# A change to a kernel

A Trainium2 kernel in raw Bass. Each change is traced through the code before it is run; then its result is given, and at the end why.

## The inputs

From the reference program:

~~~python
kernel_name = 'mk_seq_postln_d1_jaxref_r8_8416f4'
_drawn_inputs = setup_inputs
def setup_inputs(seed: int=0):
    np.random.seed(seed)
    _w = jnp.asarray
    def _L0_attn_setup():
        import jax, jax.numpy as jnp
        import numpy as np
        INFTY_APPROX = 1e+30
        ROTARY_BASE = 10000.0
        D_HEAD = 128
        def rope(x, base=ROTARY_BASE):
            *_, length, width = x.shape
            half = width // 2
            positions = jnp.arange(length)[:, None].astype(jnp.float32)
            ang_freqs = jnp.power(base, -jnp.arange(half) / half)[None, :]
            radians = positions * ang_freqs
            cos = jnp.cos(radians).astype(x.dtype)[None, None]
            sin = jnp.sin(radians).astype(x.dtype)[None, None]
            even, odd = jnp.split(x, 2, axis=-1)
            return jnp.concatenate([even * cos - odd * sin, even * sin + odd * cos], axis=-1)
        key = jax.random.key(seed)
        ks = jax.random.split(key, 5)
        B, T, M, H, D = (2, 256, 128, 8, D_HEAD)
        x = jax.random.normal(ks[0], (B, T, M), dtype=jnp.float32)
        scale = M ** (-0.5)
        wq = jax.random.normal(ks[1], (M, H, D), dtype=jnp.float32) * scale
        wk = jax.random.normal(ks[2], (M, H, D), dtype=jnp.float32) * scale
        wv = jax.random.normal(ks[3], (M, H, D), dtype=jnp.float32) * scale
        wo = jax.random.normal(ks[4], (H, D, M), dtype=jnp.float32) * scale
        return {'x': x, 'wq': wq, 'wk': wk, 'wv': wv, 'wo': wo}
    _L0_attn_in = _L0_attn_setup()
    def _L0_ffn_setup():
        import jax, jax.numpy as jnp
        import numpy as np
        EPS = 1e-12
        def rms_norm(t, gamma):
            n = jnp.maximum(jnp.linalg.norm(t, axis=-1, keepdims=True), EPS)
            scale = jnp.sqrt(jnp.asarray(t.shape[-1], t.dtype))
            return t / n * scale * gamma
        key = jax.random.key(seed)
        ks = jax.random.split(key, 4)
        b, s, d = (4, 512, 128)
        e, t = (8, 64)
        hidden = 4 * d
        return {'x': jax.random.normal(ks[0], (b, s, d), dtype=jnp.float32), 'gamma_x': jnp.ones((d,), dtype=jnp.float32), 'gamma_slot': jnp.ones((d,), dtype=jnp.float32), 'slot_embeds': jax.random.normal(ks[1], (e, t, d), dtype=jnp.float32), 'w1': jax.random.normal(ks[2], (d, hidden), dtype=jnp.float32) * (1.0 / np.sqrt(d)), 'w2': jax.random.normal(ks[3], (hidden, d), dtype=jnp.float32) * (1.0 / np.sqrt(hidden))}
    _L0_ffn_in = _L0_ffn_setup()
    _d = {'L0_attn_x': _L0_attn_in['x'], 'L0_attn_wq': _L0_attn_in['wq'], 'L0_attn_wk': _L0_attn_in['wk'], 'L0_attn_wv': _L0_attn_in['wv'], 'L0_attn_wo': _L0_attn_in['wo'], 'L0_ffn_gamma_x': _L0_ffn_in['gamma_x'], 'L0_ffn_gamma_slot': _L0_ffn_in['gamma_slot'], 'L0_ffn_slot_embeds': _L0_ffn_in['slot_embeds'], 'L0_ffn_w1': _L0_ffn_in['w1'], 'L0_ffn_w2': _L0_ffn_in['w2']}
    _x0 = _d['L0_attn_x']
    _d['L0_attn_x'] = jax.random.normal(jax.random.fold_in(jax.random.key(seed), 1), (8, 1024, 128), dtype=_x0.dtype)
    del _x0
    return _d
def setup_inputs(seed=0):
    import zlib
    import numpy as np
    out = dict(_drawn_inputs(seed))
    spreads = {'L0_ffn_gamma_x': (1.0, 0.2), 'L0_ffn_gamma_slot': (1.0, 0.2)}
    factors = {}
    for name, (base, spread) in spreads.items():
        noise = np.random.default_rng([zlib.crc32(name.encode()), seed]).standard_normal(out[name].shape)
        drawn = base * np.exp(spread * noise) if base else spread * noise
        out[name] = jnp.asarray(drawn.astype(out[name].dtype))
    for name, factor in factors.items():
        out[name] = (out[name] * factor).astype(out[name].dtype)
    return out
~~~

## The kernel

This version passes the check below. Parts that the changes do not touch are left out, as marked.

~~~python
from contextlib import ExitStack
import numpy as np
import concourse.bass as bass
from concourse import mybir
P = 128
BANK = 512
ALU = mybir.AluOpType
ACT = mybir.ActivationFunctionType
AX = mybir.AxisListType
F32 = mybir.dt.float32
F32R = mybir.dt.float32r
BF16 = mybir.dt.bfloat16
# ... lines 13 to 19 stand in the diff
    def sb(self, name, shape, dt):
        return self.ctx.enter_context(self.nc.sbuf_tensor(name, shape, dt))
    def ps(self, name, shape):
        return self.ctx.enter_context(self.nc.psum_tensor(name, shape, F32))
    def sem(self, name):
        return self.ctx.enter_context(self.nc.semaphore(name))
def matmul_split(pe, out, stat_hi, stat_lo, mov_hi, mov_lo, start, stop):
    pe.matmul(out, stat_hi, mov_hi, start=start, stop=False, skip_group_check=True)
    pe.matmul(out, stat_hi, mov_lo, start=False, stop=False, skip_group_check=True)
    return pe.matmul(out, stat_lo, mov_hi, start=False, stop=stop, skip_group_check=True)
def wait_apart(eng, sem, value, ticks):
    eng.wait_ge(sem, value)
    eng.sem_inc(ticks, 1)
def f32(ap):
    return ap.bitcast(F32)
def prepare_block(nc, x, wq, wk, wv, wo, w_split, x_split):
    B, T, M = x.shape
    H = wq.shape[1]
    NT = T // P
    with ExitStack() as ctx:
# ... lines 40 to 48 stand in the diff
        ident_made = s.sem("ident_made0")
# ... lines 50 to 58 stand in the diff
        @block.sync
        def _(sp):
            for i, w in enumerate((wq, wk, wv)):
                sp.dma_start(w_raw[:, i, :], w.rearrange("m h d -> m (h d)")).then_inc(w_landed, 16)
# ... lines 63 to 71 stand in the diff
            pool.wait_ge(ident_made, 1)
            pool.affine_select(out=ident[:, :], in_=ident[:, :], compare_op=ALU.not_equal, fill=1.0,
                               base=0, pattern=[[-1, P]], channel_multiplier=1).then_inc(ident_made, 1)
        @block.scalar
        def _(act):
            def load(b):
                act.dma_start(x_row[:, b % 2, :, :],
                              x[b, :, :].rearrange("(t p) m -> p t m", p=P)).then_inc(x_landed[b % 2], 16)
            load(0)
            load(1)
            act.wait_ge(wv_turned, 1)
            act.activation(wv_t[:, :, :], ps_w[:, 0, :].rearrange("p (h m) -> p h m", h=H),
                           ACT.Copy).then_inc(wv_copied, 1)
            for b in range(B):
                act.wait_ge(x_turned, b + 1)
# ... lines 87 to 100 stand in the diff
            for i, (hi, lo, scale) in enumerate(((WQ_HI, WQ_LO, 1.0 / P), (WK_HI, WK_LO, 1.0))):
                raw = w_raw[:, i, :].rearrange("p (h d) -> p h d", h=H)
                dve.tensor_scalar(w_out[:, :, hi, :], raw, scale, None, ALU.mult).then_inc(qk_split, 1)
                dve.wait_ge(qk_split, 2 * i + 1)
# ... lines 105 to 118 stand in the diff
            pe.wait_ge(ident_made, 2)
            pe.wait_ge(w_landed, 64)
            for h in range(H):
                last = pe.transpose(ps_w[:, 0, h * P:(h + 1) * P], w_raw[:, 2, h * P:(h + 1) * P], ident[:, :])
            last.then_inc(wv_turned, 1)
            pe.wait_ge(wv_copied, 1)
            for h in range(H):
                last = pe.matmul(ps_w[:, 1, h * P:(h + 1) * P], wv_t[:, h, :],
                                 w_raw[:, 3, h * P:(h + 1) * P], start=True, stop=True)
            last.then_inc(wvo_made, 1)
# ... lines 129 to 135 stand in the diff
def rope_tables(T, D):
    half = D // 2
    freq = np.power(np.float32(ROTARY_BASE), -np.arange(half, dtype=np.float32) / np.float32(half))
    ang = (np.arange(T, dtype=np.float32)[:, None] * freq.astype(np.float32)[None, :]).T
    cos, sin = np.cos(ang).astype(np.float32), np.sin(ang).astype(np.float32)
    return np.concatenate([cos, cos]), np.concatenate([-sin, sin])
SLOT_TILES = ((7,), (6,), (5,), (4,), (3, 2), (1, 0))
TILES = (7, 6, 5, 4, 3, 2, 1, 0)
TURN_BANKS = tuple(
    [(s, [(t, 0, 4)]) if half == 0 else (s, [(t, 4, t + 1)])
# ... lines 146 to 153 stand in the diff
    assert NT == 8 and H % 2 == 0
    width = {t: P * (t + 1) for t in TILES}
    p_at, at = {}, 0
    for t in TILES:
        p_at[t] = at
        at += width[t]
    stat_col = {t: i for i, t in enumerate(TILES)}
# ... lines 161 to 174 stand in the diff
        inv = s.sb("inv", [P, 2, NT], F32)
        ident = s.sb("ident1", [P, P], F32)
        ident_b = s.sb("ident_b", [P, P], BF16)
        mask_b = s.sb("mask_b", [P, P], BF16)
        zeros_b = s.sb("zeros_b", [P, BANK], BF16)
        ps_slot = s.ps("ps_slot", [P, 2, T])
        ps_turn = s.ps("ps_turn", [P, 2, BANK])
# ... lines 182 to 245 stand in the diff
            pool.memset(ident_b[:, :], 0.0).then_inc(consts, 1)
            pool.memset(mask_b[:, :], 0.0).then_inc(consts, 1)
            pool.memset(zeros_b[:, :], 0.0).then_inc(consts, 1)
            pool.memset(y_out[:, :], 0.0).then_inc(y_free, 1)
            pool.wait_ge(consts, 4)
            for m in (ident, ident_b):
                pool.affine_select(out=m[:, :], in_=m[:, :], compare_op=ALU.not_equal, fill=1.0,
# ... lines 253 to 255 left out
            def rotate(which, count):
                pool.wait_ge(rot_mul, count * 2)
                pool.tensor_tensor(unrot[which][:, :], unrot[which][:, :], swapped[which][:, :],
                                   ALU.add).then_inc(rot_sum, 1)
            def norm(head_no, par, slot_no):
                wait_apart(pool, inverted, head_no * 6 + slot_no + 1, ticks)
# ... lines 262 to 267 left out
            def head(head_no, par):
                norm(head_no, par, 0)
                norm(head_no, par, 1)
                norm(head_no, par, 2)
                norm(head_no, par, 3)
                rotate(0, head_no * 2 + 3)
                norm(head_no, par, 4)
                norm(head_no, par, 5)
                rotate(1, head_no * 2 + 4)
            with pool.Fori(0, B) as b:
                with pool.Fori(0, H // 2) as pair:
                    for par in range(2):
                        head(b * H + pair * 2 + par, par)
# ... lines 281 to 339 stand in the diff
                    for par in range(2):
                        head(b * H + pair * 2 + par, par)
                act.wait_ge(pv_done, b * H + H)
# ... lines 343 to 354 stand in the diff
                    dve.tensor_reduce(neg_max[:, par, c:c + 1], slot(fill, par)[:, i * BANK:i * BANK + width[t]],
                                      AX.X, ALU.max, negate=True).then_inc(maxed, 1)
            def invert(head_no, par, slot_no):
                dve.wait_ge(exped, head_no * 6 + slot_no + 1)
# ... lines 359 to 391 stand in the diff
                nxt = 1 - par
                rowmax(head_no, par, 0)
# ... lines 394 to 453 stand in the diff
                        out = slot(fill, par)[:, i * BANK + c0:i * BANK + c0 + n]
                        pe.matmul(out, q[:, 0, rows], k[:, 0, c0:c0 + n], start=True, stop=False,
                                  skip_group_check=True)
                        if c0 + n == width[t]:
                            pe.matmul(out[:, n - P:n], ident_b[:, :], mask_b[:, :], start=False, stop=False,
                                      skip_group_check=True)
                        pe.matmul(out, q[:, 0, rows], k[:, 1, c0:c0 + n], start=False, stop=False,
                                  skip_group_check=True)
                        last = pe.matmul(out, q[:, 1, rows], k[:, 0, c0:c0 + n], start=False, stop=True,
                                         skip_group_check=True)
                last.then_inc(filled, 1)
            def turn(head_no, par, slot_no):
                c = max(stat_col[t] for t in SLOT_TILES[slot_no])
                pe.wait_ge(normed, head_no * NT + c + 1)
# ... lines 468 to 474 stand in the diff
                            last = pe.transpose(ps_turn[:, bank, at:at + P],
# ... lines 476 to 527 stand in the diff
                    loads = b * (H // 2) + pair
                    head(heads, 0, loads * 32 + 32)
                    head(heads + 1, 1, loads * 32 + 64)
                pe.wait_ge(y_copied, b + 1)
                zero_y()
def ffn_block(nc, x, y_t, gamma_x, gamma_slot, slots, w1, w2, out):
    B, T, D = x.shape
    N = slots.shape[0] * slots.shape[1]
    F = w1.shape[1]
    NT, NC, FC = T // P, N // P, F // P
    assert D == P and N == BANK and F == BANK and NT == 8 and B % 2 == 0
    with ExitStack() as ctx:
# ... lines 540 to 567 left out
        inv = s.sb("inv1", [P, 4 + NT], F32)
# ... lines 569 to 582 left out
        w_landed, in_landed = s.sem("w_landed1"), s.sem("in_landed_f")
        consts, setup, se_norm = s.sem("consts1"), s.sem("setup"), s.sem("se_norm")
        ticks, dve_ticks = s.sem("ticks1"), s.sem("dve_ticks")
        filled, turned = s.sem("filled1"), s.sem("turned1")
# ... lines 587 to 590 left out
        turn_lo, zt_lo, z_lo = s.sem("turn_lo1"), s.sem("zt_lo"), s.sem("z_lo")
        slot_in_hi, slot_in_lo = s.sem("slot_in_hi"), s.sem("slot_in_lo")
        hid_lo, proc_lo = s.sem("hid_lo"), s.sem("proc_lo")
        exped, turn_hi = s.sem("exped1"), s.sem("turn_hi1")
# ... lines 595 to 600 left out
        FILLS = 14
        F_ROWS = (3, 4, 5, 6, 7, 8, 9, 10)
        F_H01, F_H23, F_A1, F_OUT, F_BACK, F_A2 = range(11, 17)
        def slot(fill):
            return ps_slot[:, (fill - 1) % 2, :]
# ... lines 606 to 609 left out
        def turn_view(bank_no, part):
            src = ps_turn[:, bank_no % 2, :].rearrange("p (j c) -> p j c", c=P)
# ... lines 612 to 618 left out
        def _(sp):
            def load(b):
                sp.dma_start(y_in[:, :], y_t[b, :, :]).then_inc(in_landed, 16)
                sp.dma_start(x_row[:, :, :], x[b, :, :].rearrange("(t p) m -> p t m", p=P)).then_inc(in_landed, 16)
            sp.dma_start(gammas[:, 0:1], gamma_x.rearrange("(p a) -> p a", a=1)).then_inc(w_landed, 16)
            sp.dma_start(gammas[:, 1:2], gamma_slot.rearrange("(p a) -> p a", a=1)).then_inc(w_landed, 16)
            sp.dma_start(se_raw[:, :, :], slots.rearrange("e t d -> (e t) d").rearrange("(c p) d -> p c d", p=P))\
              .then_inc(w_landed, 16)
            load(0)
            sp.dma_start(w1_raw[:, :], w1).then_inc(w_landed, 16)
            sp.dma_start(w2_raw[:, :, :], w2.rearrange("(c p) d -> p c d", p=P)).then_inc(w_landed, 16)
            def batch(b, ahead):
                if ahead:
                    sp.wait_ge(added, b * 2 + 1)
                    load(b + 1)
                sp.wait_ge(out_made, b * NT + NT)
# ... lines 635 to 639 left out
            sp.wait_ge(out_free, 16 * B + 1)
        @block.gpsimd
        def _(pool):
# ... lines 643 to 648 left out
            class Steps:
                at = 0
            def step(ins, base):
                Steps.at += 1
                ins.then_inc(ln_step, 1)
                wait_apart(pool, ln_step, base + Steps.at, ticks)
# ... lines 655 to 672 left out
            def norm_rows(b, i):
                wait_apart(pool, inverted, b * 12 + i + 1, ticks)
                _, row = row_tile(i, 1)
                pool.tensor_scalar(row, row, inv[:, i:i + 1], 1.0, ALU.mult, ALU.mult).then_inc(normed, 1)
# ... lines 677 to 687 left out
            def batch(b, par, ahead):
# ... lines 689 to 706 left out
        def _(act):
            def exp(b, k):
                for i in ROW_SLOTS[k]:
                    act.wait_ge(maxed, b * 12 + i + 1)
                    src, row = row_tile(i, F_ROWS[k])
                    last = act.activation(row, src, ACT.Exp, bias=neg_max[:, i:i + 1], accum_out=sums[:, i:i + 1])
                last.then_inc(exped, 1)
            def split_turn(b, bank_no):
                act.wait_ge(turned, b * 16 + bank_no + 2)
                dst, src = turn_view(bank_no, 0)
# ... lines 717 to 725 left out
            def batch(b, ahead):
# ... lines 727 to 748 left out
                for c in range(FC):
                    fill = (F_H01, F_H23)[c // 2]
# ... lines 751 to 770 left out
        def _(dve):
# ... lines 772 to 807 left out
            def rowmax(b, k):
                dve.wait_ge(filled, b * FILLS + F_ROWS[k])
                for i in ROW_SLOTS[k]:
                    src, _ = row_tile(i, F_ROWS[k])
                    dve.tensor_reduce(neg_max[:, i:i + 1], src, AX.X, ALU.max, negate=True).then_inc(maxed, 1)
            def invert(b, k):
                dve.wait_ge(exped, b * 8 + k + 1)
                for i in ROW_SLOTS[k]:
                    dve.reciprocal(inv[:, i:i + 1], sums[:, i:i + 1]).then_inc(inverted, 1)
            def split_turn(b, bank_no):
                dve.wait_ge(turn_hi, b * 16 + bank_no + 1)
                dst, src = turn_view(bank_no, 1)
                dve.tensor_tensor(dst, src, f32(turn_view(bank_no, 0)[0]), ALU.subtract).then_inc(turn_lo, 1)
            dve.wait_ge(in_landed, 32)
# ... lines 822 to 824 left out
            def batch(b, par, ahead):
# ... lines 826 to 829 left out
                for k in range(2, 8):
# ... lines 831 to 834 left out
                    if k == 6:
# ... lines 836 to 839 left out
                        dve.scalar_tensor_tensor(slot_in[:, 1, :], ps_acc[:, 0, :], gammas[:, 0:1],
                                                 f32(slot_in[:, 0, :]), ALU.mult, ALU.subtract).then_inc(slot_in_lo, 1)
                split_turn(b, 12)
                split_turn(b, 13)
                for c in range(FC):
                    dve.wait_ge(hid_hi, b * FC + c + 1)
                    dve.tensor_tensor(hid_s[:, 1, c, :], hid[:, c, :], f32(hid_s[:, 0, c, :]),
                                      ALU.subtract).then_inc(hid_lo, 1)
                split_turn(b, 14)
                split_turn(b, 15)
                if ahead:
                    dve.wait_ge(in_landed, b * 32 + 64)
                    add_stats(b * FILLS + F_A1, F_A1, x_row, res, 0, b * 2 + 2, stats_b)
                dve.wait_ge(proc_hi, b + 1)
                dve.tensor_tensor(proc[:, 1, :], ps_acc[:, 1, :], f32(proc[:, 0, :]), ALU.subtract).then_inc(proc_lo, 1)
# ... lines 855 to 865 left out
        def _(pe):
            pe.wait_ge(consts, 3)
            def transposes(src, fill):
                for t in range(NT):
                    last = pe.transpose(slot(fill)[:, t * P:(t + 1) * P], src(t), ident[:, :])
                last.then_inc(filled, 1)
            def rows(k):
                for i in ROW_SLOTS[k]:
                    dst, _ = row_tile(i, F_ROWS[k])
                    if i < 4:
                        own = slice(i * P, (i + 1) * P)
                        for c in range(2):
                            cols = slice(c * BANK, (c + 1) * BANK)
# ... lines 879 to 884 left out
                last.then_inc(filled, 1)
            def turn(b, k):
                for n, i in enumerate(ROW_SLOTS[k]):
                    pe.wait_ge(normed, b * 12 + i + 1)
                    _, row = row_tile(i, 1)
                    for half in range(len(ROW_SLOTS[k]) % 2 + 1):
                        bank_no = 2 * k + n + half
                        pe.wait_ge(turn_lo, b * 16 + bank_no + 1)
# ... lines 893 to 896 left out
            pe.wait_ge(in_landed, 32)
# ... lines 898 to 904 left out
            def batch(b, ahead):
# ... lines 906 to 910 left out
                for k in range(2, 6):
                    pe.wait_ge(exped, b * 8 + k - 1)
                    rows(k)
                    turn(b, k - 1)
                pe.wait_ge(turn_lo, b * 16 + 8 + 2)
# ... lines 916 to 920 left out
                for k in range(6, 8):
                    pe.wait_ge(exped, b * 8 + k - 1)
                    rows(k)
                    turn(b, k - 1)
                for c in range(FC):
                    fill = (F_H01, F_H23)[c // 2]
                    if c % 2 == 0:
                        pe.wait_ge(exped, b * 8 + 7 + c // 2)
# ... lines 929 to 934 left out
                    if c % 2 == 1:
                        last.then_inc(filled, 1)
                turn(b, 7)
                if ahead:
                    pe.wait_ge(in_landed, b * 32 + 64)
# ... lines 940 to 949 left out
                pe.wait_ge(turn_lo, b * 16 + 16 + 2)
                pe.wait_ge(gelued, b * FC + FC)
                for h in range(2):
                    cols = slice(h * BANK, (h + 1) * BANK)
# ... lines 954 to 957 left out
                last.then_inc(filled, 1)
# ... lines 959 to 965 left out
            with pe.Fori(0, B - 1) as b:
                batch(b, True)
            batch(B - 1, False)
# ... lines 969 to 976 stand in the diff
    ffn_block(nc, x, y_t, gamma_x, gamma_slot, slots, w1, w2, out)
_INS = ["L0_attn_x", "L0_attn_wq", "L0_attn_wk", "L0_attn_wv", "L0_attn_wo", "L0_ffn_gamma_x",
        "L0_ffn_gamma_slot", "L0_ffn_slot_embeds", "L0_ffn_w1", "L0_ffn_w2"]
def kernel(**inputs):
# ... lines 981 to 983 left out
    arrays = {f"in_{name}": np.ascontiguousarray(inputs[name]) for name in _INS}
# ... lines 985 to 992 left out
~~~

## The check

Each version is built for the chip and then run in the instruction-level simulator with its race detector on. The run must end, and the outputs must be finite and agree with the reference within bounds. A version can fail by a data race, a semaphore race, a deadlock, NaN or inf, wrong values, a read of memory that it has not written, or a refusal by the build. The simulator fills memory that was never written with NaN and refuses most reads of bytes that still belong to an earlier tile.

## Change 1, to the kernel above

~~~diff
--- before.py
+++ after.py
@@ -13,7 +13,10 @@
 ROTARY_BASE = 10000.0
 MASKED = -1e30
 LN_EPS = 1e-5
-WQ_HI, WQ_LO, WK_HI, WK_LO, WVO_HI, WVO_LO = range(6)
+WQ_HI, WQ_LO, WK_HI, WK_LO, WVO = range(5)
+NW = 5
+X_HI, X_LO, X_WHOLE = range(3)
+NX = 3
 class Scope:
     def __init__(self, nc, ctx):
         self.nc, self.ctx = nc, ctx
@@ -40,9 +43,11 @@
         s = Scope(nc, ctx)
         w_raw = s.sb("w_raw", [P, 4, H * P], F32)
         wv_t = s.sb("wv_t", [P, H, P], F32)
-        w_out = s.sb("w_out", [P, H, 6, P], F32R)
+        w_out = s.sb("w_out", [P, H, 4, P], F32R)
+        wvo = s.sb("wvo", [P, H, P], F32)
         x_row = s.sb("x_row", [P, 2, NT, M], F32)
         x_out = s.sb("x_out", [P, 2, 2, T], F32R)
+        x_whole = s.sb("x_whole", [P, 2, T], F32)
         ident = s.sb("ident0", [P, P], F32)
         ps_w = s.ps("ps_w", [P, 2, H * P])
         ps_x = s.ps("ps_x", [P, 2, T])
@@ -50,9 +55,9 @@
         w_landed = s.sem("w_landed")
         qk_split = s.sem("qk_split")
         wv_turned, wv_copied = s.sem("wv_turned"), s.sem("wv_copied")
-        wvo_made, wvo_copied, wvo_split = s.sem("wvo_made"), s.sem("wvo_copied"), s.sem("wvo_split")
+        wvo_made, wvo_copied = s.sem("wvo_made"), s.sem("wvo_copied")
         x_landed = [s.sem(f"x_landed{i}") for i in range(2)]
-        x_turned, x_hi, x_lo = s.sem("x_turned"), s.sem("x_hi"), s.sem("x_lo")
+        x_turned, x_hi, x_lo, x_copied = s.sem("x_turned"), s.sem("x_hi"), s.sem("x_lo"), s.sem("x_copied")
         x_stored = [s.sem(f"x_stored{i}") for i in range(2)]
         w_stored = s.sem("w_stored")
         block = ctx.enter_context(nc.Block())
@@ -63,9 +68,11 @@
             sp.dma_start(w_raw[:, 3, :].rearrange("p (h m) -> p h m", h=H),
                          wo.rearrange("h d m -> d h m")).then_inc(w_landed, 16)
             sp.wait_ge(qk_split, 4)
-            sp.wait_ge(wvo_split, 1)
-            sp.dma_start(w_split.rearrange("h m s d -> m h s d"), f32(w_out[:, :, :, :])).then_inc(w_stored, 16)
-            sp.wait_ge(w_stored, 16)
+            out = w_split.rearrange("h m s d -> m h s d")
+            sp.dma_start(out[:, :, 0:WVO, :], f32(w_out[:, :, :, :])).then_inc(w_stored, 16)
+            sp.wait_ge(wvo_copied, 1)
+            sp.dma_start(out[:, :, WVO, :], wvo[:, :, :]).then_inc(w_stored, 16)
+            sp.wait_ge(w_stored, 32)
         @block.gpsimd
         def _(pool):
             pool.memset(ident[:, :], 0.0).then_inc(ident_made, 1)
@@ -87,14 +94,16 @@
                 if b + 2 < B:
                     load(b + 2)
                 if b >= 2:
-                    act.wait_ge(x_stored[b % 2], 16 * (b // 2))
-                act.activation(x_out[:, b % 2, 0, :], ps_x[:, b % 2, :], ACT.Copy).then_inc(x_hi, 1)
+                    act.wait_ge(x_stored[b % 2], 32 * (b // 2))
+                act.activation(x_whole[:, b % 2, :], ps_x[:, b % 2, :], ACT.Copy).then_inc(x_copied, 1)
+                act.wait_ge(x_copied, b + 1)
+                act.activation(x_out[:, b % 2, 0, :], x_whole[:, b % 2, :], ACT.Copy).then_inc(x_hi, 1)
                 act.wait_ge(x_lo, b + 1)
-                act.dma_start(x_split[b, :, :, :], f32(x_out[:, b % 2, :, :])).then_inc(x_stored[b % 2], 16)
-                if b == B - 1:
-                    act.dma_start(x_split[B, :, :, :], f32(x_out[:, b % 2, :, :])).then_inc(x_stored[b % 2], 16)
-            act.wait_ge(x_stored[0], 16 * (B // 2))
-            act.wait_ge(x_stored[1], 16 * (B // 2 + 1))
+                for at in (b, B) if b == B - 1 else (b,):
+                    act.dma_start(x_split[at, :, 0:X_WHOLE, :], f32(x_out[:, b % 2, :, :])).then_inc(x_stored[b % 2], 16)
+                    act.dma_start(x_split[at, :, X_WHOLE, :], x_whole[:, b % 2, :]).then_inc(x_stored[b % 2], 16)
+            act.wait_ge(x_stored[0], 32 * (B // 2))
+            act.wait_ge(x_stored[1], 32 * (B // 2 + 1))
         @block.vector
         def _(dve):
             dve.wait_ge(w_landed, 64)
@@ -105,14 +114,10 @@
                 dve.scalar_tensor_tensor(w_out[:, :, lo, :], raw, scale, f32(w_out[:, :, hi, :]),
                                          ALU.mult, ALU.subtract).then_inc(qk_split, 1)
             dve.wait_ge(wvo_made, 1)
-            made = ps_w[:, 1, :].rearrange("p (h m) -> p h m", h=H)
-            dve.tensor_copy(w_out[:, :, WVO_HI, :], made).then_inc(wvo_copied, 1)
-            dve.wait_ge(wvo_copied, 1)
-            dve.tensor_tensor(w_out[:, :, WVO_LO, :], made, f32(w_out[:, :, WVO_HI, :]),
-                              ALU.subtract).then_inc(wvo_split, 1)
+            dve.tensor_copy(wvo[:, :, :], ps_w[:, 1, :].rearrange("p (h m) -> p h m", h=H)).then_inc(wvo_copied, 1)
             for b in range(B):
                 dve.wait_ge(x_hi, b + 1)
-                dve.tensor_tensor(x_out[:, b % 2, 1, :], ps_x[:, b % 2, :], f32(x_out[:, b % 2, 0, :]),
+                dve.tensor_tensor(x_out[:, b % 2, 1, :], x_whole[:, b % 2, :], f32(x_out[:, b % 2, 0, :]),
                                   ALU.subtract).then_inc(x_lo, 1)
         @block.tensor
         def _(pe):
@@ -129,7 +134,7 @@
             for b in range(B):
                 pe.wait_ge(x_landed[b % 2], 16 * (b // 2 + 1))
                 if b >= 2:
-                    pe.wait_ge(x_lo, b - 1)
+                    pe.wait_ge(x_copied, b - 1)
                 for t in range(NT):
                     last = pe.transpose(ps_x[:, b % 2, t * P:(t + 1) * P], x_row[:, b % 2, t, :], ident[:, :])
                 last.then_inc(x_turned, 1)
@@ -146,8 +151,11 @@
      for s, t in enumerate((7, 6, 5, 4)) for half in range(2)]
     + [(4, [(3, 0, 4)]), (4, [(2, 0, 3)]), (5, [(1, 0, 2), (0, 0, 1)])])
 NB_TURN = len(TURN_BANKS)
-BANKS_G1 = 8
+BANKS_HIGH = 8
 FILLS = 9
+F_V0 = 3
+F_S7, F_S6, F_Q, F_S5, F_K, F_S4, F_S32, F_V, F_S10, F_S7_NEXT, F_S6_NEXT = range(4, 15)
+SCORE_FILLS = (F_S7, F_S6, F_S5, F_S4, F_S32, F_S10)
 def attention_block(nc, w_split, x_split, rope_c, rope_s, y_t, B, H, T):
     NT = T // P
     D = P
@@ -161,14 +169,16 @@
     with ExitStack() as ctx:
         s = Scope(nc, ctx)
         rope = s.sb("rope", [P, 2, T], F32)
-        w_in = [s.sb(f"w_in{i}", [P, 6, D], F32R) for i in range(2)]
+        w_in = [s.sb(f"w_in{i}", [P, 4, D], F32R) for i in range(2)]
+        wvo_in = [s.sb(f"wvo_in{i}", [P, D], F32) for i in range(2)]
         x_in = [s.sb(f"x_in{i}", [P, 2, T], F32R) for i in range(2)]
+        xw_in = [s.sb(f"xw_in{i}", [P, T], F32) for i in range(2)]
         qk = [[s.sb(f"{n}{i}", [P, 2, T], F32R) for n in "qk"] for i in range(2)]
-        v_in = [s.sb(f"v{i}", [P, 2, T], F32R) for i in range(2)]
+        v_in = [s.sb(f"v{i}", [P, T], F32) for i in range(2)]
         unrot = [s.sb(f"unrot_{n}", [P, T], F32) for n in "qk"]
         swapped = [s.sb(f"swapped_{n}", [P, T], F32) for n in "qk"]
         probs = s.sb("probs", [P, at], F32)
-        pt = [s.sb("pt_low", [P, 2, 4, BANK], F32R), s.sb("pt_high", [P, 2, 8, BANK], F32R)]
+        pt = [s.sb("pt_low", [P, 4, BANK], F32), s.sb("pt_high", [P, 8, BANK], F32)]
         y_out = s.sb("y_out", [P, T], F32)
         neg_max = s.sb("neg_max", [P, 2, NT], F32)
         sums = s.sb("sums", [P, 2, NT], F32)
@@ -182,64 +192,73 @@
         ps_y = s.ps("ps_y", [P, 2, BANK])
         consts, ticks = s.sem("consts"), s.sem("ticks")
         rope_landed = s.sem("rope_landed")
-        in_landed = [s.sem(f"in_landed{i}") for i in range(2)]
+        w_landed = [s.sem(f"w_landed{i}") for i in range(2)]
+        x_landed = [s.sem(f"x_landed_a{i}") for i in range(2)]
         filled = s.sem("filled")
         turned = s.sem("turned")
-        y_zeroed = s.sem("y_zeroed")
         pv_done = s.sem("pv_done")
         maxed = s.sem("maxed")
         inverted = s.sem("inverted")
-        v_lo, rot_mul, qk_lo, turn_lo = s.sem("v_lo"), s.sem("rot_mul"), s.sem("qk_lo"), s.sem("turn_lo")
+        v_copied, rot_mul, qk_lo = s.sem("v_copied"), s.sem("rot_mul"), s.sem("qk_lo")
         exped = s.sem("exped")
-        v_hi, qk_raw, qk_hi, turn_hi = s.sem("v_hi"), s.sem("qk_raw"), s.sem("qk_hi"), s.sem("turn_hi")
+        qk_raw, qk_hi, turn_copied = s.sem("qk_raw"), s.sem("qk_hi"), s.sem("turn_copied")
         y_copied, y_free = s.sem("y_copied"), s.sem("y_free")
         normed = s.sem("normed")
         rot_sum = s.sem("rot_sum")
         swap_landed = [s.sem(f"swap_landed_{n}") for n in "qk"]
-        F_S7, F_S6, F_V, F_S5, F_Q, F_S4, F_K, F_S32, F_S10 = range(3, 12)
         def slot(fill, par):
             return ps_slot[:, (fill + par * FILLS - 1) % 2, :]
-        def turn_views(bank_no, par, part):
+        def turn_views(bank_no, par):
             at = 0
             bank = (bank_no + par * NB_TURN) % 2
             for t, j0, j1 in TURN_BANKS[bank_no][1]:
                 c = (t % 4) * P
                 src = ps_turn[:, bank, at:at + (j1 - j0) * P].rearrange("p (j c) -> p j c", c=P)
-                yield pt[t // 4][:, part, j0:j1, c:c + P], src
+                yield pt[t // 4][:, j0:j1, c:c + P], src
                 at += (j1 - j0) * P
         block = ctx.enter_context(nc.Block())
         @block.sync
         def _(sp):
-            sp.dma_start(rope[:, 0, :], rope_c).then_inc(rope_landed, 16)
-            sp.dma_start(rope[:, 1, :], rope_s).then_inc(rope_landed, 16)
-            def load(w_head, x_batch, par):
-                sp.dma_start(f32(w_in[par][:, :, :]), w_split[w_head, :, :, :]).then_inc(in_landed[par], 16)
-                sp.dma_start(f32(x_in[par][:, :, :]), x_split[x_batch, :, :, :]).then_inc(in_landed[par], 16)
+            def load_w(head, par):
+                sp.dma_start(f32(w_in[par][:, :, :]), w_split[head, :, 0:WVO, :]).then_inc(w_landed[par], 16)
+                sp.dma_start(wvo_in[par][:, :], w_split[head, :, WVO, :]).then_inc(w_landed[par], 16)
+            def load_x(batch, par):
+                sp.dma_start(f32(x_in[par][:, :, :]), x_split[batch, :, 0:X_WHOLE, :]).then_inc(x_landed[par], 16)
+                sp.dma_start(xw_in[par][:, :], x_split[batch, :, X_WHOLE, :]).then_inc(x_landed[par], 16)
             def swap(which, raw_count):
                 sp.wait_ge(qk_raw, raw_count)
                 for half in range(2):
                     sp.dma_start(swapped[which][64 * half:64 * half + 64, :],
                                  unrot[which][64 - 64 * half:128 - 64 * half, :]).then_inc(swap_landed[which], 16)
-            load(0, 0, 0)
-            load(1, 0, 1)
+            load_w(0, 0)
+            load_x(0, 0)
+            sp.dma_start(rope[:, 0, :], rope_c).then_inc(rope_landed, 16)
+            sp.dma_start(rope[:, 1, :], rope_s).then_inc(rope_landed, 16)
+            load_w(1, 1)
+            load_x(0, 1)
             swap(0, 1)
             swap(1, 2)
             def head(head_no, par, next_w, next_x):
-                sp.wait_ge(filled, head_no * FILLS + F_V)
-                load(next_w, next_x, par)
+                sp.wait_ge(filled, head_no * FILLS + F_S6)
+                load_w(next_w, par)
+                if next_x is None:
+                    sp.sem_inc(x_landed[par], 32)
+                else:
+                    load_x(next_x, par)
                 swap(0, head_no * 2 + 3)
                 swap(1, head_no * 2 + 4)
             with sp.Fori(0, B) as b:
                 with sp.Fori(0, H // 2 - 1) as pair:
                     for par in range(2):
-                        head(b * H + pair * 2 + par, par, pair * 2 + 2 + par, b)
+                        head(b * H + pair * 2 + par, par, pair * 2 + 2 + par, None)
                 for par in range(2):
                     head(b * H + (H - 2 + par), par, par, b + 1)
                 sp.wait_ge(y_copied, b + 1)
                 sp.dma_start(y_t[b, :, :], y_out[:, :]).then_inc(y_free, 16)
             sp.wait_ge(y_free, 16 * B + 1)
             for par in range(2):
-                sp.wait_ge(in_landed[par], 32 * (B * H // 2 + 1))
+                sp.wait_ge(w_landed[par], 32 * (B * H // 2 + 1))
+                sp.wait_ge(x_landed[par], 32 * (B * H // 2 + 1))
         @block.gpsimd
         def _(pool):
             pool.memset(ident[:, :], 0.0).then_inc(consts, 1)
@@ -281,59 +300,53 @@
         @block.scalar
         def _(act):
             def exp(head_no, par, slot_no):
-                fill = (F_S7, F_S6, F_S5, F_S4, F_S32, F_S10)[slot_no]
                 for i, t in enumerate(SLOT_TILES[slot_no]):
                     c = stat_col[t]
                     act.wait_ge(maxed, head_no * NT + c + 1)
-                    src = slot(fill, par)[:, i * BANK:i * BANK + width[t]]
+                    src = slot(SCORE_FILLS[slot_no], par)[:, i * BANK:i * BANK + width[t]]
                     last = act.activation(probs[:, p_at[t]:p_at[t] + width[t]], src, ACT.Exp,
                                           bias=neg_max[:, par, c:c + 1], accum_out=sums[:, par, c:c + 1])
                 last.then_inc(exped, 1)
-            def raw(which, fill_no, par, fill, count):
+            def raw(which, fill_no, fill, par):
                 act.wait_ge(filled, fill_no)
-                if count is not None:
-                    act.wait_ge(qk_lo, count)
                 act.activation(unrot[which][:, :], slot(fill, par), ACT.Copy).then_inc(qk_raw, 1)
             def split_hi(which, par, count):
                 act.wait_ge(rot_sum, count)
                 act.activation(qk[par][which][:, 0, :], unrot[which][:, :], ACT.Copy).then_inc(qk_hi, 1)
-            def v_split_hi(head_no, par):
-                act.wait_ge(filled, head_no * FILLS + F_V)
-                for h in range(2):
-                    cols = slice(h * BANK, (h + 1) * BANK)
-                    act.activation(v_in[par][:, 0, cols], slot(F_V, par)[:, cols], ACT.Copy).then_inc(v_hi, 1)
-            def turn_split_hi(head_no, par, bank_no):
+            def copy_turn(head_no, par, bank_no):
                 act.wait_ge(turned, head_no * NB_TURN + bank_no + 1)
-                for dst, src in turn_views(bank_no, par, 0):
+                for dst, src in turn_views(bank_no, par):
                     last = act.activation(dst, src, ACT.Copy)
-                last.then_inc(turn_hi, 1)
-            raw(0, 1, 0, 1, None)
-            raw(1, 2, 0, 2, None)
+                last.then_inc(turn_copied, 1)
+            act.sem_inc(turn_copied, 2)
+            raw(0, 1, 1, 0)
+            raw(1, 2, 2, 0)
             split_hi(0, 0, 1)
             split_hi(1, 0, 2)
             def head(head_no, par):
                 nxt = 1 - par
                 exp(head_no, par, 0)
                 exp(head_no, par, 1)
-                v_split_hi(head_no, par)
-                turn_split_hi(head_no, par, 0)
-                turn_split_hi(head_no, par, 1)
+                act.wait_ge(qk_lo, head_no * 2 + 1)
+                raw(0, head_no * FILLS + F_Q, F_Q, par)
+                copy_turn(head_no, par, 0)
+                copy_turn(head_no, par, 1)
                 exp(head_no, par, 2)
-                turn_split_hi(head_no, par, 2)
-                turn_split_hi(head_no, par, 3)
-                raw(0, head_no * FILLS + F_Q, par, F_Q, head_no * 2 + 1)
-                turn_split_hi(head_no, par, 4)
-                turn_split_hi(head_no, par, 5)
+                copy_turn(head_no, par, 2)
+                copy_turn(head_no, par, 3)
+                act.wait_ge(qk_lo, head_no * 2 + 2)
+                raw(1, head_no * FILLS + F_K, F_K, par)
                 exp(head_no, par, 3)
-                raw(1, head_no * FILLS + F_K, par, F_K, head_no * 2 + 2)
-                turn_split_hi(head_no, par, 6)
-                turn_split_hi(head_no, par, 7)
+                copy_turn(head_no, par, 4)
+                copy_turn(head_no, par, 5)
                 exp(head_no, par, 4)
+                copy_turn(head_no, par, 6)
+                copy_turn(head_no, par, 7)
                 exp(head_no, par, 5)
                 split_hi(0, nxt, head_no * 2 + 3)
-                turn_split_hi(head_no, par, 8)
-                turn_split_hi(head_no, par, 9)
-                turn_split_hi(head_no, par, 10)
+                copy_turn(head_no, par, 8)
+                copy_turn(head_no, par, 9)
+                copy_turn(head_no, par, 10)
                 split_hi(1, nxt, head_no * 2 + 4)
             with act.Fori(0, B) as b:
                 with act.Fori(0, H // 2) as pair:
@@ -343,12 +356,11 @@
                 act.wait_ge(y_free, b * 16 + 1)
                 act.activation(y_out[:, :].rearrange("p (g c) -> p g c", g=2), ps_y[:, :, :],
                                ACT.Copy).then_inc(y_copied, 1)
-            exp(B * H, 0, 0)
         @block.vector
         def _(dve):
             dve.wait_ge(rope_landed, 32)
             def rowmax(head_no, par, slot_no):
-                fill = (F_S7, F_S6, F_S5, F_S4, F_S32, F_S10)[slot_no]
+                fill = SCORE_FILLS[slot_no]
                 dve.wait_ge(filled, head_no * FILLS + fill)
                 for i, t in enumerate(SLOT_TILES[slot_no]):
                     c = stat_col[t]
@@ -359,33 +371,24 @@
                 c = stat_col[SLOT_TILES[slot_no][0]]
                 n = len(SLOT_TILES[slot_no])
                 dve.reciprocal(inv[:, par, c:c + n], sums[:, par, c:c + n]).then_inc(inverted, 1)
-            def rotate_mul_first(which, count):
+            def rotate_mul_cos(which, count):
                 dve.wait_ge(swap_landed[which], count * 32)
                 dve.tensor_tensor(unrot[which][:, :], unrot[which][:, :], rope[:, 0, :], ALU.mult).then_inc(rot_mul, 1)
-            def rotate_mul_second(which):
+            def rotate_mul_sin(which):
                 dve.tensor_tensor(swapped[which][:, :], swapped[which][:, :], rope[:, 1, :],
                                   ALU.mult).then_inc(rot_mul, 1)
             def split_lo(which, par, count):
                 dve.wait_ge(qk_hi, count)
                 dve.tensor_tensor(qk[par][which][:, 1, :], unrot[which][:, :], f32(qk[par][which][:, 0, :]),
                                   ALU.subtract).then_inc(qk_lo, 1)
-            def v_split_lo(head_no, par):
-                for h in range(2):
-                    dve.wait_ge(v_hi, head_no * 2 + h + 1)
-                    cols = slice(h * BANK, (h + 1) * BANK)
-                    dve.tensor_tensor(v_in[par][:, 1, cols], slot(F_V, par)[:, cols], f32(v_in[par][:, 0, cols]),
-                                      ALU.subtract).then_inc(v_lo, 1)
-            def turn_split_lo(head_no, par, bank_no):
-                dve.wait_ge(turn_hi, head_no * NB_TURN + bank_no + 1)
-                for (dst, src), (hi, _) in zip(turn_views(bank_no, par, 1), turn_views(bank_no, par, 0)):
-                    last = dve.tensor_tensor(dst, src, f32(hi), ALU.subtract)
-                last.then_inc(turn_lo, 1)
-            for par in range(2):
-                dve.memset(inv[:, par, :], 0.0).then_inc(turn_lo, 1)
-            dve.wait_ge(turn_lo, 2)
-            for which in range(2):
-                rotate_mul_first(which, 1)
-                rotate_mul_second(which)
+            def copy_v(fill_no, fill, par, v_par):
+                dve.wait_ge(filled, fill_no)
+                dve.tensor_copy(v_in[v_par][:, :], slot(fill, par)).then_inc(v_copied, 1)
+            rotate_mul_cos(0, 1)
+            rotate_mul_sin(0)
+            copy_v(F_V0, F_V0, 0, 0)
+            rotate_mul_cos(1, 1)
+            rotate_mul_sin(1)
             split_lo(0, 0, 1)
             split_lo(1, 0, 2)
             def head(head_no, par):
@@ -394,60 +397,44 @@
                 rowmax(head_no, par, 1)
                 invert(head_no, par, 0)
                 invert(head_no, par, 1)
-                v_split_lo(head_no, par)
-                turn_split_lo(head_no, par, 0)
-                turn_split_lo(head_no, par, 1)
                 rowmax(head_no, par, 2)
-                turn_split_lo(head_no, par, 2)
                 invert(head_no, par, 2)
-                turn_split_lo(head_no, par, 3)
-                turn_split_lo(head_no, par, 4)
-                turn_split_lo(head_no, par, 5)
+                rotate_mul_cos(0, head_no + 2)
                 rowmax(head_no, par, 3)
-                rotate_mul_first(0, head_no + 2)
+                rotate_mul_sin(0)
                 invert(head_no, par, 3)
-                rotate_mul_second(0)
-                turn_split_lo(head_no, par, 6)
-                turn_split_lo(head_no, par, 7)
                 rowmax(head_no, par, 4)
+                invert(head_no, par, 4)
+                copy_v(head_no * FILLS + F_V, F_V, par, nxt)
+                rotate_mul_cos(1, head_no + 2)
                 rowmax(head_no, par, 5)
-                invert(head_no, par, 4)
-                rotate_mul_first(1, head_no + 2)
+                rotate_mul_sin(1)
                 invert(head_no, par, 5)
-                rotate_mul_second(1)
                 split_lo(0, nxt, head_no * 2 + 3)
-                turn_split_lo(head_no, par, 8)
-                turn_split_lo(head_no, par, 9)
-                turn_split_lo(head_no, par, 10)
                 split_lo(1, nxt, head_no * 2 + 4)
             with dve.Fori(0, B) as b:
                 with dve.Fori(0, H // 2) as pair:
                     for par in range(2):
                         head(b * H + pair * 2 + par, par)
-            rowmax(B * H, 0, 0)
         @block.tensor
         def _(pe):
             pe.wait_ge(consts, 7)
-            def project(which, w_par, in_count, fill, par, free_sem, free_count):
-                pe.wait_ge(in_landed[w_par], in_count)
-                if free_sem is not None:
-                    pe.wait_ge(free_sem, free_count)
+            def project_qk(which, w_par, fill, par):
                 hi, lo = ((WQ_HI, WQ_LO), (WK_HI, WK_LO))[which]
                 for c in range(2):
                     cols = slice(c * BANK, (c + 1) * BANK)
                     last = matmul_split(pe, slot(fill, par)[:, cols], w_in[w_par][:, hi, :], w_in[w_par][:, lo, :],
                                         x_in[w_par][:, 0, cols], x_in[w_par][:, 1, cols], True, True)
                 last.then_inc(filled, 1)
-            def project_v(w_par, fill, par, free_count):
-                pe.wait_ge(exped, free_count)
+            def project_v(w_par, fill, par):
                 for t in range(NT):
                     cols = slice(t * P, (t + 1) * P)
-                    last = matmul_split(pe, slot(fill, par)[:, cols], x_in[w_par][:, 0, cols], x_in[w_par][:, 1, cols],
-                                        w_in[w_par][:, WVO_HI, :], w_in[w_par][:, WVO_LO, :], True, True)
+                    last = pe.matmul(slot(fill, par)[:, cols], xw_in[w_par][:, cols], wvo_in[w_par][:, :],
+                                     start=True, stop=True)
                 last.then_inc(filled, 1)
-            def scores(of_par, tiles, fill, par):
+            def scores(of_par, slot_no, fill, par):
                 q, k = qk[of_par]
-                for i, t in enumerate(tiles):
+                for i, t in enumerate(SLOT_TILES[slot_no]):
                     rows = slice(t * P, (t + 1) * P)
                     for c0 in range(0, width[t], BANK):
                         n = min(BANK, width[t] - c0)
@@ -468,7 +455,7 @@
                 for bank_no, (from_slot, parts) in enumerate(TURN_BANKS):
                     if from_slot != slot_no:
                         continue
-                    pe.wait_ge(turn_lo, head_no * NB_TURN + bank_no + 1)
+                    pe.wait_ge(turn_copied, head_no * NB_TURN + bank_no + 1)
                     bank, at = (bank_no + par * NB_TURN) % 2, 0
                     for t, j0, j1 in parts:
                         for j in range(j0, j1):
@@ -476,52 +463,61 @@
                                                 probs[:, p_at[t] + j * P:p_at[t] + (j + 1) * P], ident[:, :])
                             at += P
                     last.then_inc(turned, 1)
-            def weigh(par, g):
-                for j in range(4 * g + 4):
+            def weigh(par, g, j_first, j_end):
+                for j in range(j_first, j_end):
                     c0 = max(0, j - 4 * g) * P
-                    keys = slice(j * P, (j + 1) * P)
-                    last = matmul_split(pe, ps_y[:, g, c0:BANK], v_in[par][:, 0, keys], v_in[par][:, 1, keys],
-                                        pt[g][:, 0, j, c0:BANK], pt[g][:, 1, j, c0:BANK], False, False)
+                    last = pe.matmul(ps_y[:, g, c0:BANK], v_in[par][:, j * P:(j + 1) * P], pt[g][:, j, c0:BANK],
+                                     start=False, stop=False, skip_group_check=True)
                 return last
             def zero_y():
                 for g in range(2):
                     pe.matmul(ps_y[:, g, :], zeros_b[:, 0:P], zeros_b[:, :], start=True, stop=False,
                               skip_group_check=True)
-            project(0, 0, 32, 1, 0, None, 0)
-            project(1, 0, 32, 2, 0, None, 0)
+            pe.wait_ge(w_landed[0], 32)
+            pe.wait_ge(x_landed[0], 32)
+            project_qk(0, 0, 1, 0)
+            project_qk(1, 0, 2, 0)
+            pe.wait_ge(qk_raw, 1)
+            project_v(0, F_V0, 0)
             pe.wait_ge(qk_lo, 2)
-            scores(0, (7,), F_S7, 0)
-            scores(0, (6,), F_S6, 0)
-            project_v(0, F_V, 0, 1)
+            scores(0, 0, F_S7, 0)
+            pe.wait_ge(v_copied, 1)
+            scores(0, 1, F_S6, 0)
             zero_y()
-            def head(head_no, par, next_in):
+            def head(head_no, par, inputs):
                 nxt = 1 - par
+                pe.wait_ge(w_landed[nxt], inputs)
+                pe.wait_ge(x_landed[nxt], inputs)
+                pe.wait_ge(exped, head_no * 6 + 1)
+                project_qk(0, nxt, F_Q, par)
                 turn(head_no, par, 0)
                 pe.wait_ge(exped, head_no * 6 + 2)
-                scores(par, (5,), F_S5, par)
+                scores(par, 2, F_S5, par)
                 turn(head_no, par, 1)
-                project(0, nxt, next_in, F_Q, par, v_lo, head_no * 2 + 2)
+                pe.wait_ge(qk_raw, head_no * 2 + 3)
+                project_qk(1, nxt, F_K, par)
+                pe.wait_ge(exped, head_no * 6 + 3)
+                scores(par, 3, F_S4, par)
                 turn(head_no, par, 2)
-                pe.wait_ge(exped, head_no * 6 + 3)
-                scores(par, (4,), F_S4, par)
-                project(1, nxt, next_in, F_K, par, qk_raw, head_no * 2 + 3)
+                pe.wait_ge(qk_raw, head_no * 2 + 4)
+                scores(par, 4, F_S32, par)
+                pe.wait_ge(exped, head_no * 6 + 4)
+                project_v(nxt, F_V, par)
                 turn(head_no, par, 3)
-                pe.wait_ge(exped, head_no * 6 + 4)
-                scores(par, (3, 2), F_S32, par)
-                pe.wait_ge(qk_raw, head_no * 2 + 4)
-                scores(par, (1, 0), F_S10, par)
-                pe.wait_ge(turn_lo, head_no * NB_TURN + 2 + BANKS_G1)
-                weigh(par, 1)
+                pe.wait_ge(exped, head_no * 6 + 5)
+                scores(par, 5, F_S10, par)
+                pe.wait_ge(turn_copied, head_no * NB_TURN + 2 + BANKS_HIGH)
+                weigh(par, 1, 0, 4)
                 turn(head_no, par, 4)
                 turn(head_no, par, 5)
+                weigh(par, 1, 4, 8)
                 pe.wait_ge(qk_lo, head_no * 2 + 4)
-                pe.wait_ge(exped, head_no * 6 + 5)
-                scores(nxt, (7,), F_S10 + 1, par)
+                pe.wait_ge(v_copied, head_no + 2)
+                scores(nxt, 0, F_S7_NEXT, par)
                 pe.wait_ge(exped, head_no * 6 + 6)
-                scores(nxt, (6,), F_S10 + 2, par)
-                pe.wait_ge(turn_lo, head_no * NB_TURN + 2 + NB_TURN)
-                weigh(par, 0).then_inc(pv_done, 1)
-                project_v(nxt, F_S10 + 3, par, head_no * 6 + 7)
+                scores(nxt, 1, F_S6_NEXT, par)
+                pe.wait_ge(turn_copied, head_no * NB_TURN + 2 + NB_TURN)
+                weigh(par, 0, 0, 4).then_inc(pv_done, 1)
             with pe.Fori(0, B) as b:
                 with pe.Fori(0, H // 2) as pair:
                     heads = b * H + pair * 2
@@ -969,8 +965,8 @@
 def build(nc, x, wq, wk, wv, wo, gamma_x, gamma_slot, slots, w1, w2, rope_c, rope_s, out):
     B, T, M = x.shape
     H = wq.shape[1]
-    w_split = nc.dram_tensor("w_split", (H, M, 6, P), F32, kind="Internal").ap()
-    x_split = nc.dram_tensor("x_split", (B + 1, M, 2, T), F32, kind="Internal").ap()
+    w_split = nc.dram_tensor("w_split", (H, M, NW, P), F32, kind="Internal").ap()
+    x_split = nc.dram_tensor("x_split", (B + 1, M, NX, T), F32, kind="Internal").ap()
     y_t = nc.dram_tensor("y_t", (B, M, T), F32, kind="Internal").ap()
     prepare_block(nc, x, wq, wk, wv, wo, w_split, x_split)
     attention_block(nc, w_split, x_split, rope_c, rope_s, y_t, B, H, T)
~~~

### Trace

1. Hunks, in order.
 - Constants: five weight planes (`WVO` = 4) and three x planes (`X_WHOLE` = 2).
 - Prepare buffers: `w_out` shrinks to 4 planes; `wvo` and `x_whole` are new in F32.
 - Prepare semaphores: `wvo_split` goes, `x_copied` arrives.
 - Prepare SP: two stores into `w_split`, `w_stored` to 32.
 - Prepare ACT, DVE, PE: `ps_x` goes to `x_whole`, then to hi and lo; two stores per batch; PE waits on `x_copied`.
 - Attention fill numbers: V0 = 3, S7..S6_NEXT = 4..14.
 - Attention buffers: `wvo_in`, `xw_in`; `v_in` and `pt` become single F32.
 - Attention semaphores: `in_landed` becomes `w_landed{i}` and `x_landed_a{i}`; `v_copied` and `turn_copied` replace the hi/lo pairs.
 - Attention SP: x reloaded once per batch, otherwise `sem_inc(x_landed[par], 32)`.
 - ACT, DVE, PE: new order, tail `exp`/`rowmax` removed, V path in plain F32.
 - DRAM shapes: `NW`, `NX`.

2. Prepare, x path. ACT waits `x_turned` b+1, writes `x_whole[b%2]`, waits `x_copied` b+1, then writes hi. DVE waits `x_hi` b+1 and reads `x_whole`. PE at b=2 waits `x_copied` >= 1, so `ps_x[0]` of b=0 has been read; at b=7 it waits 6, so b=5 is read. DVE no longer reads `ps_x`, so dropping `x_lo` from that wait is sound. Reuse of `x_whole[0]` at b=2 waits `x_stored[0]` >= 32, both stores of b=0; at b=6 it waits 96, three batches. At b=7 the loop `(b, B)` adds 64, so parity 1 ends at 3*32+64 = 160 = 32*(4+1), and parity 0 at 128. The increments total exactly what each wait asks, so no partial DMA count can meet one.

3. Prepare, weights. `qk_split` reaches 4 before the first store, and `wvo_copied` 1 follows the DVE copy. Planes 0..3 and plane 4 together cover all of `w_split`. The first store's inner `s d` run is 512 contiguous elements, the same form as the earlier full store. Every plane is written and awaited at 32.

4. Slot parity. Fill number f of head h has global number 9h+f, and `slot` uses (f+9*par-1)%2. S7_NEXT at par 0 gives (13-1)%2 = 0, and S7 read at par 1 gives (4+9-1)%2 = 0. At par 1 the pair gives 21 and 3, both odd. PE issues Q6, S5 7, K8, S4 9, S32 10, V11, S10 12, S7_NEXT 13, S6_NEXT 14, so every `filled` count names its own fill.

5. Is each slot free before its next fill? Start: V0 waits `qk_raw` 1; S7 waits `qk_lo` 2, beyond the k copy; S6 waits `v_copied` 1. Head h: Q after `exped` 6h+1 (S7 read); S5 after 6h+2; K after `qk_raw` 2h+3 (Q read); S4 after 6h+3; S32 after `qk_raw` 2h+4 (K read); V after 6h+4; S10 after 6h+5; S7_NEXT after `v_copied` h+2; S6_NEXT after 6h+6. Each `exp` itself waits `maxed`, so the DVE reader is covered. All nine close.

6. Bank sharing between engines. `raw` is ACT only, `copy_v` DVE only. S32 puts tiles 3 and 2 in separate banks, so a DVE `rowmax` of tile 2 beside the ACT `exp` of tile 3 touches different banks. The Trainium skill's PSUM page makes collision a matter of bank and quadrant, so this is clean.

7. Turn banks. `act.sem_inc(turn_copied, 2)` replaces the two `inv` memsets. PE waits 11h+bank_no+1, so copies through bank_no-2 are done. Bank 0 and bank 1 of head 0 are met by the seed alone; bank 2 needs 3, one copy. The first copy waits for `turned`, after PE's first wait. Was the memset also needed as initialization? `invert` writes columns c..c+n-1 for each slot, including both columns of slots 4 and 5, before `inverted`; the body of `norm` is partly left out, but its wait on `inverted` for its slot is printed. No printed read needs the memset.

8. `pt` and `weigh`. `weigh(1, 0, 4)` waits 11h+10, the seed plus eight high banks. Group 1 at j=4 reads tiles 4..7 and at j=5 starts at column 128, tiles 5..7, all written. `weigh(0)` waits 11h+13. The next head's copies wait `turned`, which PE raises after the old reads; the TensorE page of the Trainium skill states that matmuls finish in program order.

9. `v_in`. Head h writes `v_in[nxt]` after `filled` 9h+11, which follows head h-1's `weigh` in PE order. Head h+1 reads it after PE passed `v_copied` h+2. Head 0 reads the V0 copy after `v_copied` 1.

10. `x_landed` by two kinds of increment. Could SP's `sem_inc` overtake a load still landing? SP in head h first waits `filled` 9h+5, which is head h-1's S6_NEXT; PE waited `x_landed` for head h before it. For head 0, PE waited 32 at the start. So the old count is complete and consumed before each increment. The final count is 32*(8*8/2+1) = 1056, reached by 32 updates of 32 plus the first load. The same `filled` wait follows head h's Q, K and V, so overwriting `w_in`, `wvo_in`, `x_in` and `xw_in` is safe. The last two heads load batch b+1, and plane B exists.

11. Rotation buffers. `raw(0)` waits `qk_lo` 2h+1 and `raw(1)` 2h+2: the previous `split_lo`, after the Pool add. `swap` waits `qk_raw` 2h+3 and 2h+4; cos waits 32*(h+2); sin writes `swapped` later on DVE. Pool needs 4h+6 and 4h+8 in `rot_mul`, the totals after q and k.

12. Deadlock, one head. ACT's raw Q lets PE issue K; copies 2 and 3 need turn 1, which precedes K; exp 3 needs S4, which needs only exp 2. DVE reaches `copy_v` after invert 4, needing exp 4, which needs S32. V needs only exp 3. S10 needs exp 4; rowmax 5 precedes exp 5. `qk_lo` 2h+4 needs copies 8..10, whose turns PE issued earlier. Pool's q rotation precedes norm 4, and its multiplies precede invert 4. No cycle. The removed tail `exp` and `rowmax` served only the old `project_v` wait 6h+7, also removed.

13. Operands. `project_v` multiplies F32 by F32, tokens on output partitions, 128 columns each with `start=True, stop=True`, the form prepare's `wvo` product already has. `weigh` has at most 512 moving columns and accumulates on `zero_y`. Unsplit F32 does not lower precision. SBUF in attention shrinks.

14. Names. Attention now makes `w_landed0` and `w_landed1`, and the ffn block makes `s.sem("w_landed1")`. Other names differ across blocks (`filled1`, `in_landed_f`, `x_landed_a`), so is a repeat refused? Attention's `ExitStack` closes before the ffn allocates, so the two never live together. The Trainium skill does not say whether a repeated name is refused; this remains the open risk.

15. Weighing. All counts, slots and lifetimes close. The riskiest new access is SP's reload beside `sem_inc(x_landed[par], 32)`, closed by `sp.wait_ge(filled, head_no * FILLS + F_S6)`. The one residue is a build refusal over the reused name, which no printed line establishes. The forecast is a pass.

Verdict before the run: it passes the check (chance of passing: 66 in 100).

### Result

The version passed the check.

## Why change 1 passed

A near version failed with a data race:

~~~text
PsumBankConflict: PSUM bank conflict (core 0): DVE READ(ps_x) and the earlier Activation READ(ps_x) both use PSUM bank 4, partitions 0-31, and nothing orders them: the earlier instruction is Activation instruction #6 and engine DVE is only synchronized with Activation instructions through #5.
Prior Instruction I-77 : ACT Activation out=[dt.float32@x_whole_set:[[2048, 128], [1, 1024]]] in=[dt.float32@ps_x_set:[[2048, 128], [1, 1024]], 0, 1, 0] func=ActivationFunctionType.Copy  update:S[x_copied]++1
[cut]
~~~

From that version to this one:

~~~diff
--- before.py
+++ after.py
@@ -96,8 +96,8 @@
                 if b >= 2:
                     act.wait_ge(x_stored[b % 2], 32 * (b // 2))
-                act.activation(x_out[:, b % 2, 0, :], ps_x[:, b % 2, :], ACT.Copy).then_inc(x_hi, 1)
                 act.activation(x_whole[:, b % 2, :], ps_x[:, b % 2, :], ACT.Copy).then_inc(x_copied, 1)
+                act.wait_ge(x_copied, b + 1)
+                act.activation(x_out[:, b % 2, 0, :], x_whole[:, b % 2, :], ACT.Copy).then_inc(x_hi, 1)
                 act.wait_ge(x_lo, b + 1)
-                act.wait_ge(x_copied, b + 1)
                 for at in (b, B) if b == B - 1 else (b,):
                     act.dma_start(x_split[at, :, 0:X_WHOLE, :], f32(x_out[:, b % 2, :, :])).then_inc(x_stored[b % 2], 16)
@@ -118,5 +118,5 @@
             for b in range(B):
                 dve.wait_ge(x_hi, b + 1)
-                dve.tensor_tensor(x_out[:, b % 2, 1, :], ps_x[:, b % 2, :], f32(x_out[:, b % 2, 0, :]),
+                dve.tensor_tensor(x_out[:, b % 2, 1, :], x_whole[:, b % 2, :], f32(x_out[:, b % 2, 0, :]),
                                   ALU.subtract).then_inc(x_lo, 1)
         @block.tensor
@@ -135,5 +135,4 @@
                 pe.wait_ge(x_landed[b % 2], 16 * (b // 2 + 1))
                 if b >= 2:
-                    pe.wait_ge(x_lo, b - 1)
                     pe.wait_ge(x_copied, b - 1)
                 for t in range(NT):
~~~

The easiest place to break was the `x` path of the prepare block, where ACT and DVE both need the transposed batch. Here ACT alone reads `ps_x`: it copies it to `x_whole`, then `act.wait_ge(x_copied, b + 1)` holds it until that copy lands, and both later readers use SBUF. ACT makes hi from `x_whole`, and DVE subtracts from `x_whole[:, b % 2, :]` after `x_hi`. PE refills `ps_x` after `x_copied` reaches b-1, which now covers its only reader.

In the near version ACT read `ps_x` twice: hi first, raising `x_hi`, then the whole copy, raising `x_copied`. DVE waited only for `x_hi` and read `ps_x` itself, so nothing ordered it with ACT's second read. The message names that pair: the ACT copy into `x_whole` and a DVE read, both in PSUM bank 4, with DVE synchronized only through Activation instruction #5 while the copy is #6.

The deciding rule is in the PSUM page and the message: two engines in one bank and quadrant need ordering, reads against reads included. The kernel before the change had one ACT read of `ps_x` per batch, and `x_hi` ordered it before DVE's.

On a chip. No chip run of this version is shown, and a pass in the simulator leaves that open.

The trace in hindsight. The forecast was right. Step 2 decided it: it found that DVE no longer reads `ps_x` and that `x_copied` protects the refill, though it did not name the read-read bank conflict that the move to `x_whole` avoids. Step 6 applied the bank rule only to attention.

The count in step 10 holds: per parity the updates number B*H/2 = 32 and the first load adds one more 32, so 1056 is right and the words agree; 

Step 14's doubt over `w_landed1` is settled for the build: the repeated name was accepted. Step 7 rested partly on Pool's `norm`, whose body is left out.

To carry over. When a change adds a second PSUM read on one engine, check that what another engine waits for before touching that bank covers the last of those reads, even if both only read.
